# A change to a kernel

A Trainium2 kernel in Tile for eight cores. Each change is traced through the code before it is run; then its result is given, and at the end why.

## The inputs

From the reference program:

~~~python
kernel_name = 'mk_adj_preln_d4_adj_r2_586047'
~~~

The reference program's inputs, by name, type and shape, before any split over the cores:

~~~text
x: bfloat16 [4096, 128]
adj: bfloat16 [4096, 4096]
L0_gnn_weight: bfloat16 [128, 128]
L0_gnn_bias: bfloat16 [128]
L1_gnn_W: bfloat16 [128, 128]
L1_gnn_b: bfloat16 [128]
L2_gnn_W_in: bfloat16 [128, 128]
L2_gnn_W_out: bfloat16 [128, 128]
L3_gnn_W1: bfloat16 [128, 128]
L3_gnn_b1: bfloat16 [128]
L3_gnn_W2: bfloat16 [128, 128]
L3_gnn_b2: bfloat16 [128]
~~~

## The kernel

This version passes the check below. Parts that the changes do not touch are left out, as marked.

~~~python
import math
from contextlib import ExitStack
import numpy as np
import concourse.bass as bass
import concourse.tile as tile
from concourse import mybir
F32 = mybir.dt.float32
BF16 = mybir.dt.bfloat16
U32 = mybir.dt.uint32
ALU = mybir.AluOpType
ACT = mybir.ActivationFunctionType
AX = mybir.AxisListType
N_CORES = 8
N = 4096
F = 128
R = N // N_CORES
H = 2
T = 2
KT = N // 128
HR = R // H
# ... lines 21 to 24 left out
SMALL = 1e-3
LN_SHIFT = 36
U16 = mybir.dt.uint16
LNEXP = "natural_log_exp_and_others"
def input_shard_spec():
    return {"x": (("core_a", "core_b", "hbm"), None)}
def kernel(tc, ins, outs):
# ... lines 32 to 35 left out
    V, S, G, PE = nc.vector, nc.scalar, nc.gpsimd, nc.tensor
    with ExitStack() as st:
        st.enter_context(tc.manual_schedule(engines={mybir.EngineType.PE}))
        const = st.enter_context(tc.tile_pool(name="const", bufs=1))
        big = st.enter_context(tc.tile_pool(name="big", bufs=1))
        gat = st.enter_context(tc.tile_pool(name="gat", bufs=1))
        small = st.enter_context(tc.tile_pool(name="small", bufs=1))
        psum_cm = ExitStack()
        ps = psum_cm.enter_context(tc.tile_pool(name="ps", bufs=1, space=bass.MemoryType.PSUM))
        early = ExitStack()
        work = early.enter_context(tc.tile_pool(name="work", bufs=1))
        gearly = early.enter_context(tc.tile_pool(name="gearly", bufs=1))
        pid = nc.sync.partition_id()
        def acc_tile(cols, name):
            return ps.tile([128, cols], F32, name=name, tag="acc", bufs=3)
        def sm_tile(shape, dt, name):
            return ps.tile(shape, dt, name=name, tag="sm", bufs=3)
        def nosync(later, earlier):
            tc.add_manual_dep(
                later.ins, earlier.ins.name,
                mybir.DependencyInfo(mybir.DependencyClass.NoSync, mybir.DependencyReason.DATA), reason="table order",
            )
        xs = [const.tile([128, T, F], F32, name=f"xs{h}") for h in range(H)]
        x_bf = const.tile([128, H, T, F], BF16, name="x_bf")
# ... lines 60 to 66 left out
        S.dma_start(out=w["L0_gnn_weight"][:], in_=ins["L0_gnn_weight"][:, :])
        bias_b = const.tile([128, F], BF16, name="bias_b")
        S.dma_start(out=bias_b[:], in_=ins["L0_gnn_bias"][:].partition_broadcast(128))
        bias_c = const.tile([128, 1], BF16, name="bias_c")
        S.dma_start(out=bias_c[:], in_=ins["L0_gnn_bias"][:].unsqueeze(1))
        S.preload_act_table_set(LNEXP)
        stage_cm = tc.tile_pool(name="stage", bufs=1)
        stage = stage_cm.__enter__()
        a_nat = [stage.tile([128, H, T, 1024], BF16, name=f"a_nat{c}") for c in range(4)]
        for c in range(4):
            for h in range(H):
                nc.sync.dma_start(
                    out=a_nat[c][:, h],
                    in_=adj[bass.ds(pid * R + h * HR, HR), c * 1024 : (c + 1) * 1024].rearrange("(p t) k -> p t k", t=T),
                )
        for name in ("L1_gnn_W", "L2_gnn_W_in", "L2_gnn_W_out", "L3_gnn_W1", "L3_gnn_W2"):
            nc.sync.dma_start(out=w[name][:], in_=ins[name][:, :])
        b_l1 = const.tile([1, T, F], BF16, name="b_l1")
        for t in range(T):
            nc.sync.dma_start(out=b_l1[:, t], in_=ins["L1_gnn_b"][:].unsqueeze(0))
        b1c = const.tile([128, 1], BF16, name="b1c")
        nc.sync.dma_start(out=b1c[:], in_=ins["L3_gnn_b1"][:].unsqueeze(1))
        b2_b = const.tile([128, F], BF16, name="b2_b")
# ... lines 90 to 96 stand in the diff
        def column(value, name, parts=128, cols=1):
            c = const.tile([parts, cols], F32, name=name)
            G.memset(c[:], value)
            return c
# ... lines 101 to 115 stand in the diff
        GS = [128, N_CORES, T, F]
        g_xt, g_h1 = pair(gearly, GS, BF16, "g_xt"), pair(gearly, GS, BF16, "g_h1")
        g_x1, g_h2 = pair(gearly, GS, BF16, "g_x1"), pair(gearly, GS, BF16, "g_h2")
# ... lines 119 to 130 stand in the diff
        m_h2, m_hd, m_u = pair(gat, MS, BF16, "m_h2"), pair(gat, MS, BF16, "m_hd"), pair(gat, MS, BF16, "m_u")
# ... lines 132 to 147 stand in the diff
        def sm(name, cols):
            return small.tile([128, cols], F32, name=name)
        def vts(o, i, s1, op0, s2=None, op1=None):
            if op1 is None:
                return V.tensor_scalar(out=o, in0=i, scalar1=s1, scalar2=None, op0=op0)
            return V.tensor_scalar(out=o, in0=i, scalar1=s1, scalar2=s2, op0=op0, op1=op1)
        def power(dst, src, e, bias=0.0):
            first = S.activation(dst, src, ACT.Ln, bias=bias)
            return first, S.activation(dst, dst, ACT.Exp, scale=e)
        def ln_norm2(dst, src):
            return S.activation(dst, src, ACT.Ln, scale=float(2.0**LN_SHIFT))
        def norm_of(dst, lnv):
# ... lines 160 to 181 stand in the diff
            return lambda r, h, t: aT[:, r, h, t, rh * HR : (rh + 1) * HR]
        def half_pass(acc, g, rh, first=False, last=False, lo=0, hi=N_CORES * T):
            gt, h = g
            for i in range(lo, hi):
                r, t = divmod(i, T)
                PE.matmul(
                    acc, lhsT=gt[:, r, t], rhs=row_cols(rh)(r, h, t), start=first and i == 0,
                    stop=last and i == N_CORES * T - 1,
                )
        def both_halves(accs, g, h, first):
            ms = []
            for r in range(N_CORES):
                for t in range(T):
                    for rh in range(H):
                        ms.append(
                            PE.matmul(
                                accs[rh][:], lhsT=g[:, r, t], rhs=row_cols(rh)(r, h, t), start=first and r + t == 0,
                                stop=False,
                            )
                        )
            return ms[0]
        def big_pass(g, name, finish):
            accs = [acc_tile(HR, f"{name}{rh}") for rh in range(H)]
            both_halves(accs, g[0], 0, True)
            half_pass(accs[0][:], (g[1], 1), 0, last=True)
            half_pass(accs[1][:], (g[1], 1), 1, hi=8)
            finish(0, accs[0])
            half_pass(accs[1][:], (g[1], 1), 1, lo=8, last=True)
            finish(1, accs[1])
        def keep_warm(n):
            wt = acc_tile(512, f"warm{len(warmed)}")
            warmed.append(wt)
# ... lines 214 to 260 stand in the diff
        vts(hbc[:], bias_c[:], run[:], ALU.mult)
# ... lines 262 to 286 stand in the diff
        V.tensor_copy(wb[:], wb_ps[:, 0:1])
        transpose_rows(1)
        for i in range(HT):
            PE.matmul(wb_ps[:, 1 + i : 2 + i], lhsT=hT[:, i], rhs=wb[:], start=True, stop=True)
        mh = sm("mh", HT)
        V.tensor_copy(mh[:], wb_ps[:, 1:])
        def two_artanh_over(dst, q, clip, name):
            qq, l1, l2 = sm("qq_" + name, HT), sm("l1_" + name, HT), sm("l2_" + name, HT)
            vts(l2[:], q, SMALL, ALU.max, clip, ALU.min)
            S.activation(l1[:], l2[:], ACT.Ln, bias=1.0, scale=1.0)
            S.activation(l2[:], l2[:], ACT.Ln, bias=1.0, scale=-1.0)
            vts(qq[:], q, SMALL, ALU.max)
            V.reciprocal(qq[:], qq[:])
            V.tensor_sub(l1[:], l1[:], l2[:])
            V.tensor_mul(dst, l1[:], qq[:])
        def norm(dst, n2):
            vts(n2, n2, MIN_NORM2, ALU.max)
            ln_norm2(dst, n2)
            norm_of(dst, dst)
        kap, n2h, nh, n2m, nm = sm("kap", HT), sm("n2h", HT), sm("nh", HT), sm("n2m", HT), sm("nm", HT)
        junk = work.tile([128, F], F32, name="junk")
        for i in range(HT):
            S.activation(junk[:], h0[i // T][:, i % T], ACT.Square, accum_out=n2h[:, i : i + 1])
        norm(nh[:], n2h[:])
        two_artanh_over(kap[:], nh[:], ONE_MINUS, "x")
        vts(kap[:], kap[:], 0.5, ALU.mult)
# ... lines 313 to 326 stand in the diff
        V.tensor_mul(x2[:], x2[:], x2[:])
        V.tensor_mul(xy[:], rs[:], mh[:])
        vts(den[:], xy[:], 2.0, ALU.mult, 1.0, ALU.add)
        vts(cb[:], x2[:], -1.0, ALU.mult, 1.0, ALU.add)
        vts(ca[:], den[:], y2[:], ALU.add)
        V.scalar_tensor_tensor(out=den[:], in0=x2[:], scalar=y2[:], in1=den[:], op0=ALU.mult, op1=ALU.add)
        q1, q2, q3 = sm("q1", HT), sm("q2", HT), sm("q3", HT)
        V.tensor_mul(q2[:], cb[:], xy[:])
        V.tensor_mul(q1[:], ca[:], x2[:])
        V.tensor_mul(q3[:], cb[:], cb[:])
        V.scalar_tensor_tensor(out=q1[:], in0=q2[:], scalar=2.0, in1=q1[:], op0=ALU.mult, op1=ALU.add)
        V.tensor_mul(q1[:], q1[:], ca[:])
        V.scalar_tensor_tensor(out=q1[:], in0=q3[:], scalar=y2[:], in1=q1[:], op0=ALU.mult, op1=ALU.add)
        vts(q1[:], q1[:], MIN_NORM2, ALU.max)
        ln_norm2(q2[:], q1[:])
        norm_of(q2[:], q2[:])
        rden = sm("rden", HT)
        vts(den[:], den[:], 1e-15, ALU.max)
        V.reciprocal(rden[:], den[:])
        V.tensor_mul(q2[:], q2[:], rden[:])
        ff, al, be = sm("ff", HT), sm("al", HT), sm("be", HT)
        vts(rden[:], rden[:], 0.5, ALU.mult)
        V.tensor_mul(al[:], ca[:], rs[:])
        V.tensor_mul(al[:], al[:], rden[:])
        V.tensor_mul(be[:], cb[:], rden[:])
        two_artanh_over(ff[:], q2[:], MAXNORM, "p")
        V.tensor_mul(be[:], be[:], ff[:])
        V.tensor_mul(al[:], al[:], ff[:])
        tmp = work.tile([128, HT, F], F32, name="tmp")
        for h in range(H):
            for t in range(T):
                i = h * T + t
                S.mul(tmp[:, i], hb[:], be[:, i : i + 1])
                V.scalar_tensor_tensor(
                    out=m_xt[h][:, t], in0=mx[:, i], scalar=al[:, i : i + 1], in1=tmp[:, i], op0=ALU.mult, op1=ALU.add
                )
# ... lines 363 to 368 stand in the diff
        )
        def load_cols(rs_, after):
            for r in rs_:
                for h in range(H):
                    lo = r * R + h * HR
                    d = nc.sync.dma_start(
                        out=a_col[:, r, h], in_=adj[lo : lo + HR, bass.ds(pid * R, R)].rearrange("(p t) c -> p t c", t=T)
                    )
                    tc.add_manual_dep(
                        d.ins, after.ins.name,
# ... lines 379 to 397 stand in the diff
            for t in range(T):
                PE.matmul(nrm_ps[:, t : t + 1], lhsT=s2[:, t * 128 : (t + 1) * 128], rhs=ones_t[:, 0:1], start=True, stop=True)
            r_ps = sm_tile([128, T, 128], BF16, f"r_ps{h}")
            for t in range(T):
                PE.transpose(r_ps[:, t], rT[:, t * 128 : (t + 1) * 128], ident[:])
            for t in range(T):
                PE.matmul(nrm_ps[:, T + t : T + t + 1], lhsT=r2[:, t * 128 : (t + 1) * 128], rhs=ones_t[:, 0:1], start=True, stop=True)
            v2, lv = sm(f"v2{h}", 2 * T), sm(f"lv{h}", 2 * T)
            nr, gg, vn, cf = sm(f"nr{h}", T), sm(f"gg{h}", T), sm(f"vn{h}", T), sm(f"cf{h}", T)
            vts(v2[:], nrm_ps[:], MIN_NORM2, ALU.max)
            ln_norm2(lv[:], v2[:])
            inv_norm_of(gg[:], lv[:, 0:T])
            norm_of(nr[:], lv[:, T:])
            vts(gg[:], gg[:], ART_MAX, ALU.mult, 1.0, ALU.min)
            V.tensor_mul(vn[:], nr[:], gg[:])
            vts(vn[:], vn[:], SMALL, ALU.max)
            tanh_over(cf[:], vn[:], f"s{h}", T)
            V.tensor_mul(cf[:], cf[:], gg[:])
            for t in range(T):
                V.scalar_tensor_tensor(
                    out=xs[h][:, t], in0=r_ps[:, t], scalar=cf[:, t : t + 1], in1=xs[h][:, t], op0=ALU.mult, op1=ALU.add
                )
            last_lnexp.append(layernorm_relu(m_h1[h], h, f"a{h}")[1])
            gather(g_h1[h][:], m_h1[h][:], PTF)
        accs = [acc_tile(HR, f"s_acc{rh}") for rh in range(H)]
        load_cols(range(N_CORES), both_halves(accs, g_xt[0], 0, True))
        half_pass(accs[0][:], (g_xt[1], 1), 0, last=True)
        half_pass(accs[1][:], (g_xt[1], 1), 1, hi=8)
# ... lines 426 to 432 stand in the diff
                PE.matmul(
                    zz[h][:].rearrange("p t f -> p (t f)"), lhsT=ones_t[0:1, :], rhs=b_l1[:].rearrange("o t f -> o (t f)"),
                    start=True, stop=False,
                )
            return zz
        def l1_half(zz, acc, h, name):
            nT = work.tile([128, HR], BF16, name=f"nT{name}{h}")
# ... lines 440 to 449 stand in the diff
        silus = []
        zza = l1_bias("a")
        def finish_l1a(h, acc):
            l1_half(zza, acc, h, "a")
            silus.append(S.activation(m_x1[h][:], zza[h][:], ACT.Silu))
# ... lines 455 to 465 stand in the diff
            silus.append(S.activation(sl[h][:], zzb[h][:], ACT.Silu))
        big_pass(g_x1, "q_acc", finish_l1b)
        to_lnexp = S.preload_act_table_set(LNEXP)
        for i in silus:
            nosync(i, to_silu)
            nosync(to_lnexp, i)
        for h in range(H):
# ... lines 473 to 496 stand in the diff
        rdeg = const.tile([128, 2 * HT], F32, name="rdeg")
        vts(rdeg[:], deg[:], 0.0, ALU.is_le)
        V.tensor_max(rdeg[:], rdeg[:], deg[:])
# ... lines 500 to 533 stand in the diff
        for h in range(H):
            gather(hd_view[h], m_hd[h][:], PTF)
        early.close()
        work = st.enter_context(tc.tile_pool(name="work2", bufs=1))
        vpool = st.enter_context(tc.tile_pool(name="vpool", bufs=1))
        NCH, NBUF = 4, 3
        pk = [[vpool.tile([128, 4, HR], U32, name=f"pk{b}_{c}") for c in range(NCH)] for b in range(NBUF)]
        for b in range(NBUF):
            for c in range(NCH):
                ch, q = divmod(c, 2)
                G.iota(pk[b][c][:], pattern=[[R, 4], [1, HR]], base=q * 4 * R + ch * HR, channel_multiplier=0)
# ... lines 545 to 557 stand in the diff
            zT_ps = sm_tile([128, HR], F32, f"zT_ps{h}")
            PE.matmul(zT_ps[:], lhsT=w["L3_gnn_W1"][:], rhs=yT[:], start=True, stop=True)
            z1 = work.tile([128, HR], F32, name=f"z1{h}")
            S.activation(z1[:], zT_ps[:], ACT.Identity, bias=b1f[:])
            z1v = z1[:].rearrange("f (t p) -> f t p", t=T)
            V.scalar_tensor_tensor(
# ... lines 564 to 593 stand in the diff
        d2n = [const.tile([128, T], F32, name=f"d2n{h}") for h in range(H)]
        gr = [[vpool.tile([128, F], BF16, name=f"gr{i}_{j}") for j in range(4)] for i in range(HT)]
        def nearest(h):
            sv = s4[h]
            for t in range(T):
                words = mx8[h * T + t][:].bitcast(BF16)
                vts(sv[:, t], words[:, 1:8:2], -2.0, ALU.mult, 0.0, ALU.max)
            S.activation(sv[:], sv[:], ACT.Ln, bias=eps10[:])
            S.activation(sv[:], sv[:], ACT.Exp, scale=0.5)
            S.activation(sv[:], sv[:], ACT.Exp, scale=-0.5)
            deg2 = sm(f"deg2{h}", T)
            V.tensor_reduce(out=deg2[:], in_=sv[:], op=ALU.add, axis=AX.X)
            V.tensor_add(deg2[:], deg2[:], deg[:, h * T : (h + 1) * T])
            power(d2n[h][:], deg2[:], -0.5)
# ... lines 608 to 623 stand in the diff
                ch, q = divmod(c, 2)
                vps = ps2.tile([128, 4, HR], F32, name="vps", tag="vps", bufs=2)
                halves = [(vps[:, 2 * k : 2 * k + 2], slice(q * 4 + 2 * k, q * 4 + 2 * k + 2)) for k in range(2)]
                for o_, sl_ in halves:
                    PE.matmul(o_, lhsT=lh, rhs=g_z[ch][:, sl_], start=True, stop=False)
                for o_, sl_ in halves:
                    PE.matmul(o_, lhsT=sq_rows[:], rhs=g_sq[ch][:, sl_], start=False, stop=True)
# ... lines 631 to 668 stand in the diff
                for j in range(4):
                    if j % 2:
                        S.mul(dg[i][:, j], ident[:], cw[:, t, j : j + 1])
                    else:
                        vts(dg[i][:, j], ident[:], cw[:, t, j : j + 1], ALU.mult)
                for j in range(4):
                    PE.matmul(
                        o_ps[h][:, t * 128 : (t + 1) * 128], lhsT=gr[i][j][:], rhs=dg[i][:, j], start=False,
                        stop=(t == T - 1 and j == 3),
                    )
            oo = work.tile([128, HR], BF16, name=f"oo{h}")
            S.copy(oo[:], o_ps[h][:])
            f_ps = ps2.tile([128, T, F], F32, name="f_ps", tag="x", bufs=2)
            for t in range(T):
                PE.matmul(f_ps[:, t], lhsT=oo[:, t * 128 : (t + 1) * 128], rhs=w["L3_gnn_W2"][:], start=True, stop=True)
            for t in range(T):
                V.scalar_tensor_tensor(
                    out=m_out[h][:, t], in0=f_ps[:, t], scalar=d2n[h][:, t : t + 1], in1=xb[h][:, t], op0=ALU.mult, op1=ALU.add
                )
            gather(g_out[h][:], m_out[h][:], PTF)
# ... lines 689 to 692 left out
~~~

## The check

Each version is built for the chip and then run in the instruction-level simulator with its race detector on. The run must end, and the outputs must be finite and agree with the reference within bounds. A version can fail by a data race, a semaphore race, a deadlock, NaN or inf, wrong values, a read of memory that it has not written, or a refusal by the build. The simulator fills memory that was never written with NaN and refuses most reads of bytes that still belong to an earlier tile. Tile gives a tile its slot at its first write; tiles of one tag take their slots in the order in which the code first writes them, while other ready work may be reordered; a deadlock over slots is found when the kernel is built.

## Change 1, to the kernel above

~~~diff
--- before.py
+++ after.py
@@ -90,7 +90,9 @@
         nc.sync.dma_start(out=b2_b[:], in_=ins["L3_gnn_b2"][:].partition_broadcast(128))
         ident = const.tile([128, 128], BF16, name="ident")
         ones_t = const.tile([128, 128], BF16, name="ones_t")
+        wide = const.tile([128, 512], BF16, name="wide")
         G.memset(ones_t[:], 1.0)
+        V.memset(wide[:], 0.0)
         G.affine_select(
             out=ident[:], in_=ones_t[:], pattern=[[-1, 128]], compare_op=ALU.is_equal, fill=0.0, base=0, channel_multiplier=1
         )
@@ -101,15 +103,8 @@
         eps5 = column(1e-5, "eps5")
         half_up = column(0.5 * LN_SHIFT * math.log(2.0), "half_up")
         half_dn = column(-0.5 * LN_SHIFT * math.log(2.0), "half_dn")
-        one_f = column(1.0, "one_f", 1)
-        eps10 = column(1e-10, "eps10")
-        mh_row = column(-0.5, "mh_row", cols=3)
-        nsel1, nsel2 = column(-1.0, "nsel1", 3), column(-1.0, "nsel2", 3)
-        for i, c in enumerate((nsel1, nsel2)):
-            G.affine_select(
-                out=c[:], in_=c[:], pattern=[[0, 1]], compare_op=ALU.is_gt, fill=0.0, base=-i, channel_multiplier=1
-            )
         mask16 = const.tile([128, 16], BF16, name="mask16")
+        HT = H * T
         aT = big.tile([128, N_CORES, H, T, R], BF16, name="aT")
         def pair(pool, shape, dt, name):
             return [pool.tile(shape, dt, name=f"{name}{h}") for h in range(H)]
@@ -119,12 +114,6 @@
         g_hd, g_u, g_out = pair(gat, GS, BF16, "g_hd"), pair(gat, GS, BF16, "g_u"), pair(gat, GS, BF16, "g_out")
         g_z = pair(gat, [128, N_CORES, HR], BF16, "g_z")
         g_sq = pair(gat, [128, N_CORES, HR], BF16, "g_sq")
-        sq_rows = const.tile([128, 128], BF16, name="sq_rows")
-        G.affine_select(
-            out=sq_rows[:], in_=ones_t[:], pattern=[[0, 128]], compare_op=ALU.is_gt, fill=0.0, base=3, channel_multiplier=-1
-        )
-        for h in range(H):
-            G.memset(g_sq[h][:], 0.0)
         g_rho = gat.tile([128, N_CORES, H, HR], BF16, name="g_rho")
         MS = [128, T, F]
         m_xt, m_h1, m_x1 = pair(gat, MS, BF16, "m_xt"), pair(gat, MS, BF16, "m_h1"), pair(gat, MS, BF16, "m_x1")
@@ -132,16 +121,18 @@
         m_out = pair(gat, MS, BF16, "m_out")
         m_z, m_sq = pair(gat, [128, HR], BF16, "m_z"), pair(gat, [3, HR], BF16, "m_sq")
         m_rho = pair(gat, [128, HR], BF16, "m_rho")
+        m_cs = gat.tile([128, N_CORES, HT], F32, name="m_cs")
+        g_cs = gat.tile([128, N_CORES, HT], F32, name="g_cs")
         hd_view = [hd_dram[:, :].rearrange("(r h p t) f -> h p r t f", r=N_CORES, h=H, t=T)[h] for h in range(H)]
         dests = [b[:] for g in (g_xt, g_h1, g_x1, g_h2, g_hd, g_u, g_out, g_z) for b in g] + hd_view
-        dests += [g_rho[:, :, h] for h in range(H)] + [g_sq[h][0:3] for h in range(H)]
+        dests += [g_rho[:, :, h] for h in range(H)] + [g_sq[h][0:3] for h in range(H)] + [g_cs[:]]
         cc = st.enter_context(
             tc.collective(replica_groups=[list(range(N_CORES))], shared_outs=dests, sems=len(dests))
         )
         free_sems = list(cc.sems)
-        def gather(dst, src, pattern):
+        def gather(dst, src, pattern, how="repeat"):
             s = free_sems.pop(0)
-            inc = cc.remote_dma_broadcast_einops(dst, src, remote_sem=s, repeat=pattern)
+            inc = cc.remote_dma_broadcast_einops(dst, src, remote_sem=s, **{how: pattern})
             cc.wait_inc(s, inc, acquire=[dst])
         PTF = "R p t f -> S p R t f"
         PF = "R p f -> S p R f"
@@ -160,22 +151,23 @@
             return S.activation(dst, lnv, ACT.Exp, scale=0.5, bias=half_dn[:])
         def inv_norm_of(dst, lnv):
             return S.activation(dst, lnv, ACT.Exp, scale=-0.5, bias=half_up[:])
-        def layernorm_relu(dst, h, name, rscale=None):
+        def layernorm_relu(dst, h, name, rscale=None, src=None):
+            src = xs[h][:] if src is None else src
             bn = work.tile([128, T, 6], F32, name="bn" + name)
             mv = work.tile([128, T, 2], F32, name="mv" + name)
             rstd = work.tile([128, T], F32, name="rstd" + name)
             nb = work.tile([128, T], F32, name="nb" + name)
             for t in range(T):
-                V.bn_stats(out=bn[:, t], in_=xs[h][:, t])
+                V.bn_stats(out=bn[:, t], in_=src[:, t])
             for t in range(T):
                 V.bn_aggr(out=mv[:, t], in_=bn[:, t])
             ends = power(rstd[:], mv[:, :, 1], -0.5, bias=eps5[:])
             if rscale is not None:
                 V.tensor_mul(rstd[:], rstd[:], rscale)
             V.scalar_tensor_tensor(out=nb[:], in0=mv[:, :, 0], scalar=-1.0, in1=rstd[:], op0=ALU.mult, op1=ALU.mult)
-            S.activation(dst[:, 0], xs[h][:, 0], ACT.Relu, bias=nb[:, 0:1], scale=rstd[:, 0:1])
+            S.activation(dst[:, 0], src[:, 0], ACT.Relu, bias=nb[:, 0:1], scale=rstd[:, 0:1])
             nrm = work.tile([128, F], BF16, name="nrm" + name)
-            vts(nrm[:], xs[h][:, 1], rstd[:, 1:2], ALU.mult, nb[:, 1:2], ALU.add)
+            vts(nrm[:], src[:, 1], rstd[:, 1:2], ALU.mult, nb[:, 1:2], ALU.add)
             vts(dst[:, 1], nrm[:], 0.0, ALU.max)
             return ends
         def row_cols(rh):
@@ -214,47 +206,42 @@
             for _ in range(n):
                 PE.matmul(wt[:], lhsT=ones_t[:], rhs=wide[:], start=True, stop=True)
         warmed = []
-        wide = const.tile([128, 512], BF16, name="wide")
-        G.memset(wide[:], 0.0)
-        for h in range(H):
-            V.tensor_copy(xs[h][:], x_bf[:, h])
+        for h in range(H):
+            G.tensor_copy(xs[h][:], x_bf[:, h])
         h0 = pair(work, [128, T, F], BF16, "h0")
         for h in range(H):
-            layernorm_relu(h0[h], h, f"x{h}")
+            layernorm_relu(h0[h], h, f"x{h}", src=x_bf[:, h])
         def tanh_over(dst, q, name, cols):
             e, rq = sm("te_" + name, cols), sm("tr_" + name, cols)
-            S.activation(e[:], q, ACT.Exp, scale=2.0)
+            S.activation(e[:], q, ACT.Exp, scale=-2.0)
             V.reciprocal(rq[:], q)
             vts(e[:], e[:], 1.0, ALU.add)
             V.reciprocal(e[:], e[:])
-            vts(e[:], e[:], -2.0, ALU.mult, 1.0, ALU.add)
+            vts(e[:], e[:], 2.0, ALU.mult, -1.0, ALU.add)
             V.scalar_tensor_tensor(out=dst, in0=e[:], scalar=MAXNORM, in1=rq[:], op0=ALU.min, op1=ALU.mult)
         w0T_ps = sm_tile([128, 128], BF16, "w0T_ps")
-        keep_warm(3)
+        keep_warm(2)
         PE.transpose(w0T_ps[:], w["L0_gnn_weight"][:], ident[:])
         w0T = const.tile([128, F], BF16, name="w0T")
         V.tensor_copy(w0T[:], w0T_ps[:])
-        keep_warm(6)
-        HT = H * T
+        keep_warm(5)
         hT_ps = sm_tile([128, HT, 128], BF16, "hT_ps")
         hT = work.tile([128, HT, 128], BF16, name="hT")
         for h in range(H):
             for t in range(T):
                 PE.transpose(hT_ps[:, h * T + t], h0[h][:, t], ident[:])
             V.tensor_copy(hT[:, h * T : (h + 1) * T], hT_ps[:, h * T : (h + 1) * T])
-        keep_warm(3)
-        un2, un, run, rq, y2 = sm("un2", 1), sm("un", 1), sm("run", 1), sm("rq", 1), sm("y2", 1)
+        mx = sm_tile([128, HT, F], F32, "mx")
+        for i in range(HT):
+            PE.matmul(mx[:, i], lhsT=hT[:, i], rhs=w0T[:], start=True, stop=True)
+        un2, un, run, y2 = sm("un2", 1), sm("un", 1), sm("run", 1), sm("y2", 1)
         bsq = small.tile([128, F], F32, name="bsq")
         S.activation(bsq[:], bias_b[:], ACT.Square, accum_out=un2[:])
         vts(un2[:], un2[:], MIN_NORM2, ALU.max)
         ln_norm2(un[:], un2[:])
         norm_of(un[:], un[:])
-        vts(rq[:], un[:], SMALL, ALU.max)
-        vts(un[:], rq[:], 30.0, ALU.min)
+        vts(un[:], un[:], SMALL, ALU.max)
         tanh_over(run[:], un[:], "b", 1)
-        V.reciprocal(rq[:], rq[:])
-        V.tensor_mul(run[:], run[:], un[:])
-        V.tensor_mul(run[:], run[:], rq[:])
         hb = const.tile([128, F], F32, name="hb")
         vts(hb[:], bias_b[:], run[:], ALU.mult)
         hbc = const.tile([128, 1], BF16, name="hbc")
@@ -262,25 +249,27 @@
         V.tensor_mul(y2[:], run[:], run[:])
         V.tensor_mul(y2[:], y2[:], un2[:])
         n_pt = []
+        cs_ps = acc_tile(KT, "cs_ps")
         def transpose_rows(r):
             sv = a_nat[r // 2][:, :, :, (r % 2) * R : (r % 2 + 1) * R].rearrange("p i j (h k s) -> p (i j) h k s", h=H, s=T)
             for h in range(H):
-                tag, bufs = ("pt", 2) if len(n_pt) % 5 < 2 else ("acc", 3)
+                tag, bufs = ("pt", 2) if len(n_pt) % 4 < 2 else ("acc", 3)
                 n_pt.append(h)
                 pt = ps.tile([128, T, HT, 128], BF16, name="pt", tag=tag, bufs=bufs)
                 for t in range(T):
+                    k = (r * H + h) * T + t
                     for i in range(HT):
                         PE.transpose(pt[:, t, i], sv[:, i, h, :, t], ident[:])
+                        PE.matmul(
+                            cs_ps[:, k : k + 1], lhsT=sv[:, i, h, :, t], rhs=ones_t[:, 0:1], start=(i == 0), stop=(i == HT - 1)
+                        )
                 dst = aT[:, r, h].rearrange("p k (i q) -> p k i q", i=HT)
-                if r == 0 or (r >= 5 and h == 0):
+                if r >= 5 or (r == 0 and h == 0):
                     V.tensor_copy(dst, pt[:])
                 else:
                     for t in range(T):
                         S.copy(dst[:, t], pt[:, t])
         transpose_rows(0)
-        mx = sm_tile([128, HT, F], F32, "mx")
-        for i in range(HT):
-            PE.matmul(mx[:, i], lhsT=hT[:, i], rhs=w0T[:], start=True, stop=True)
         wb_ps = sm_tile([128, 1 + HT], F32, "wb_ps")
         PE.matmul(wb_ps[:, 0:1], lhsT=w["L0_gnn_weight"][:], rhs=hbc[:], start=True, stop=True)
         wb = small.tile([128, 1], BF16, name="wb")
@@ -313,14 +302,10 @@
         for i in range(HT):
             S.activation(junk[:], mx[:, i], ACT.Square, accum_out=n2m[:, i : i + 1])
         norm(nm[:], n2m[:])
-        arg, rca, rs = sm("arg", HT), sm("rca", HT), sm("rs", HT)
-        V.tensor_mul(rca[:], kap[:], nm[:])
-        vts(arg[:], rca[:], SMALL, ALU.max, 30.0, ALU.min)
-        vts(rca[:], rca[:], SMALL, ALU.max)
+        arg, rs = sm("arg", HT), sm("rs", HT)
+        V.tensor_mul(arg[:], kap[:], nm[:])
+        vts(arg[:], arg[:], SMALL, ALU.max)
         tanh_over(rs[:], arg[:], "m", HT)
-        V.reciprocal(rca[:], rca[:])
-        V.tensor_mul(kap[:], kap[:], arg[:])
-        V.tensor_mul(kap[:], kap[:], rca[:])
         V.tensor_mul(rs[:], rs[:], kap[:])
         x2, xy, ca, cb, den = sm("x2", HT), sm("xy", HT), sm("ca", HT), sm("cb", HT), sm("den", HT)
         V.tensor_mul(x2[:], rs[:], nm[:])
@@ -363,6 +348,7 @@
             gather(g_xt[h][:], m_xt[h][:], PTF)
         for r in range(2, N_CORES):
             transpose_rows(r)
+        V.tensor_copy(m_cs[:], cs_ps[:].rearrange("p (r k) -> p r k", r=N_CORES))
         stage_cm.__exit__(None, None, None)
         a_col = early.enter_context(tc.tile_pool(name="acol", bufs=1)).tile(
             [128, N_CORES, H, T, R], BF16, name="a_col"
@@ -379,19 +365,33 @@
                         mybir.DependencyInfo(mybir.DependencyClass.Sync, mybir.DependencyReason.DATA),
                         reason="after the gather",
                     )
+        sq_rows = const.tile([128, 128], BF16, name="sq_rows")
+        G.affine_select(
+            out=sq_rows[:], in_=ones_t[:], pattern=[[0, 128]], compare_op=ALU.is_gt, fill=0.0, base=3, channel_multiplier=-1
+        )
+        for h in range(H):
+            G.memset(g_sq[h][:], 0.0)
+        one_f = column(1.0, "one_f", 1)
+        eps10 = column(1e-10, "eps10")
+        mh_row = column(-0.5, "mh_row", cols=3)
+        nsel1, nsel2 = column(-1.0, "nsel1", 3), column(-1.0, "nsel2", 3)
+        for i, c in enumerate((nsel1, nsel2)):
+            G.affine_select(
+                out=c[:], in_=c[:], pattern=[[0, 1]], compare_op=ALU.is_gt, fill=0.0, base=-i, channel_multiplier=1
+            )
         rsum_ps = ps.tile([128, 512], F32, name="rsum_ps", tag="pt", bufs=2)
-        csum_ps = ps.tile([128, 512], F32, name="csum_ps", tag="pt", bufs=2)
         def sums(dst, src, lo, hi):
             for k in range(lo, hi):
                 r, h, t = k // 4, (k // 2) % 2, k % 2
                 PE.matmul(dst[:], lhsT=ones_t[:], rhs=src[:, r, h, t], start=(k == 0), stop=(k == KT - 1))
-        sums(rsum_ps, aT, 0, 8)
         last_lnexp = []
         def finish_l0(h, acc):
+            sT = work.tile([128, HR], BF16, name=f"sT{h}")
+            S.copy(sT[:], acc[:])
+            rT = work.tile([128, HR], BF16, name=f"rT{h}")
+            vts(rT[:], sT[:], 0.0, ALU.max)
             s2 = work.tile([128, HR], BF16, name=f"s2{h}")
-            S.activation(s2[:], acc[:], ACT.Square)
-            rT = work.tile([128, HR], BF16, name=f"rT{h}")
-            vts(rT[:], acc[:], 0.0, ALU.max)
+            V.tensor_tensor(out=s2[:], in0=sT[:], in1=sT[:], op=ALU.mult)
             r2 = work.tile([128, HR], BF16, name=f"r2{h}")
             V.tensor_tensor(out=r2[:], in0=rT[:], in1=rT[:], op=ALU.mult)
             nrm_ps = sm_tile([128, 2 * T], F32, f"nrm_ps{h}")
@@ -426,7 +426,8 @@
         finish_l0(0, accs[0])
         half_pass(accs[1][:], (g_xt[1], 1), 1, lo=8, last=True)
         finish_l0(1, accs[1])
-        sums(rsum_ps, aT, 8, KT)
+        gather(g_cs[:], m_cs[:], "R p S k -> S p R k", "rearrange")
+        sums(rsum_ps, aT, 0, 22)
         def l1_bias(name):
             zz = [sm_tile([128, T, F], F32, f"zz{name}{h}") for h in range(H)]
             for h in range(H):
@@ -440,10 +441,6 @@
             V.tensor_copy(nT[:], acc[:])
             for t in range(T):
                 PE.matmul(zz[h][:, t], lhsT=nT[:, t * 128 : (t + 1) * 128], rhs=w["L1_gnn_W"][:], start=False, stop=(t == T - 1))
-        rsum_b = const.tile([1, 512], F32, name="rsum_b")
-        V.tensor_copy(rsum_b[:], rsum_ps[0:1, :])
-        d_b = const.tile([128, 512], F32, name="d_b")
-        last_lnexp += power(d_b[:], rsum_ps[:], -0.5)
         to_silu = S.preload_act_table_set("silu_and_others")
         for i in last_lnexp:
             nosync(to_silu, i)
@@ -455,11 +452,6 @@
             gather(g_x1[h][:], m_x1[h][:], PTF)
         big_pass(g_h1, "n_acc", finish_l1a)
         zzb = l1_bias("b")
-        deg_ps = sm_tile([128, 2 * HT], F32, "deg_ps")
-        for i in range(HT):
-            h, t = divmod(i, T)
-            PE.matmul(deg_ps[:, i : i + 1], lhsT=rsum_b[0:1, i * 128 : (i + 1) * 128], rhs=one_f[:], start=True, stop=True)
-        sums(csum_ps, a_col, 0, 6)
         sl = pair(work, [128, T, F], F32, "sl")
         def finish_l1b(h, acc):
             l1_half(zzb, acc, h, "b")
@@ -473,24 +465,31 @@
             V.tensor_add(xs[h][:], xs[h][:], sl[h][:])
             nosync(layernorm_relu(m_h2[h], h, f"b{h}")[0], to_lnexp)
             gather(g_h2[h][:], m_h2[h][:], PTF)
-        sums(csum_ps, a_col, 6, KT)
-        csum_b = const.tile([1, 512], F32, name="csum_b")
-        V.tensor_copy(csum_b[:], csum_ps[0:1, :])
+        sums(rsum_ps, aT, 22, KT)
+        keep_warm(6)
+        rsum_b = const.tile([1, 512], F32, name="rsum_b")
+        V.tensor_copy(rsum_b[:], rsum_ps[0:1, :])
+        d_b = const.tile([128, 512], F32, name="d_b")
+        for i in power(d_b[:], rsum_ps[:], -0.5):
+            nosync(i, to_lnexp)
+        deg = const.tile([128, 2 * HT], F32, name="deg")
+        V.tensor_reduce(out=deg[:, HT:], in_=g_cs[:].rearrange("p r k -> p k r"), op=ALU.add, axis=AX.X)
+        o_acc = acc_tile(512, "o_acc")
         i_acc = [acc_tile(HR, f"i_acc{rh}") for rh in range(H)]
-        o_acc = acc_tile(512, "o_acc")
-        for r in range(N_CORES):
-            for t in range(T):
-                for rh in range(H):
-                    PE.matmul(i_acc[rh][:], lhsT=g_h2[0][:, r, t], rhs=row_cols(rh)(r, 0, t), start=(r + t == 0), stop=False)
-                PE.matmul(o_acc[:], lhsT=g_h2[0][:, r, t], rhs=a_col[:, r, 0, t], start=(r + t == 0), stop=False)
-        for i in range(HT):
-            h, t = divmod(i, T)
-            PE.matmul(
-                deg_ps[:, HT + i : HT + i + 1], lhsT=csum_b[:].rearrange("o (h p t) -> o h t p", h=H, t=T)[:, h, t],
-                rhs=one_f[:], start=True, stop=True,
-            )
-        deg = const.tile([128, 2 * HT], F32, name="deg")
-        V.tensor_copy(deg[:], deg_ps[:])
+        for h in range(H):
+            for i in range(N_CORES * T):
+                r, t = divmod(i, T)
+                PE.matmul(
+                    o_acc[:], lhsT=g_h2[h][:, r, t], rhs=a_col[:, r, h, t], start=(h + i == 0),
+                    stop=(h == 1 and i == N_CORES * T - 1),
+                )
+            if h == 0:
+                deg_ps = sm_tile([128, HT], F32, "deg_ps")
+                for i in range(HT):
+                    PE.matmul(
+                        deg_ps[:, i : i + 1], lhsT=rsum_b[0:1, i * 128 : (i + 1) * 128], rhs=one_f[:], start=True, stop=True
+                    )
+        V.tensor_copy(deg[:, 0:HT], deg_ps[:])
         d_nat = const.tile([128, HT], F32, name="d_nat")
         for i in power(d_nat[:], deg[:, 0:HT], -0.5):
             nosync(i, to_lnexp)
@@ -500,34 +499,35 @@
         V.reciprocal(rdeg[:], rdeg[:])
         rd_nat = const.tile([128, HT], F32, name="rd_nat")
         V.reciprocal(rd_nat[:], d_nat[:])
-        for r in range(N_CORES):
-            for t in range(T):
-                PE.matmul(o_acc[:], lhsT=g_h2[1][:, r, t], rhs=a_col[:, r, 1, t], start=False, stop=(r == 7 and t == T - 1))
         oT = work.tile([128, 512], BF16, name="oT")
         V.tensor_copy(oT[:], o_acc[:])
         oTv = oT[:].rearrange("f (h p t) -> f h t p", h=H, t=T)
+        both_halves(i_acc, g_h2[0], 0, True)
+        pout, pin = [None] * H, [None] * H
+        def l2_add(h, src, i0):
+            for t in range(T):
+                i = i0 + h * T + t
+                last = V.scalar_tensor_tensor(
+                    out=xs[h][:, t], in0=src[:, t], scalar=rdeg[:, i : i + 1], in1=xs[h][:, t], op0=ALU.mult, op1=ALU.add
+                )
+            return last
+        for h in range(H):
+            pout[h] = sm_tile([128, T, F], F32, f"pout{h}")
+            for t in range(T):
+                PE.matmul(pout[h][:, t], lhsT=oTv[:, h, t], rhs=w["L2_gnn_W_out"][:], start=True, stop=True)
+            l2_add(h, pout[h], HT)
         half_pass(i_acc[0][:], (g_h2[1], 1), 0, last=True)
         iT = pair(work, [128, HR], BF16, "iT")
         S.copy(iT[0][:], i_acc[0][:])
-        half_pass(i_acc[1][:], (g_h2[1], 1), 1, hi=8)
-        pout, pin = [None] * H, [None] * H
-        for h in range(H):
-            pout[h] = sm_tile([128, T, F], F32, f"pout{h}")
-            for t in range(T):
-                PE.matmul(pout[h][:, t], lhsT=oTv[:, h, t], rhs=w["L2_gnn_W_out"][:], start=True, stop=True)
+        half_pass(i_acc[1][:], (g_h2[1], 1), 1, hi=6)
         for h in range(H):
             pin[h] = sm_tile([128, T, F], F32, f"pin{h}")
             for t in range(T):
                 PE.matmul(pin[h][:, t], lhsT=iT[h][:, t * 128 : (t + 1) * 128], rhs=w["L2_gnn_W_in"][:], start=True, stop=True)
             if h == 0:
-                half_pass(i_acc[1][:], (g_h2[1], 1), 1, lo=8, last=True)
-                V.tensor_copy(iT[1][:], i_acc[1][:])
-            for src, i0 in ((pout[h], HT), (pin[h], 0)):
-                for t in range(T):
-                    i = i0 + h * T + t
-                    V.scalar_tensor_tensor(
-                        out=xs[h][:, t], in0=src[:, t], scalar=rdeg[:, i : i + 1], in1=xs[h][:, t], op0=ALU.mult, op1=ALU.add
-                    )
+                half_pass(i_acc[1][:], (g_h2[1], 1), 1, lo=6, last=True)
+                S.copy(iT[1][:], i_acc[1][:])
+            last_add = l2_add(h, pin[h], 0)
             layernorm_relu(m_hd[h], h, f"c{h}", rscale=d_nat[:, h * T : (h + 1) * T])
             gather(g_hd[h][:], m_hd[h][:], PTF)
         keep_warm(12)
@@ -545,13 +545,15 @@
         xb = [work.tile([128, T, F], F32, name=f"xb{h}") for h in range(H)]
         for h in range(H):
             G.tensor_tensor(out=xb[h][:], in0=xs[h][:], in1=b2_b[:].unsqueeze(1).to_broadcast([128, T, F]), op=ALU.add)
-        idx16 = const.tile([128, 4 * HT + 1], U16, name="idx16")
-        G.memset(idx16[:, 4 * HT :], 0)
+        idx16 = [const.tile([128, 4 * T + 1], U16, name=f"idx16_{h}") for h in range(H)]
+        for h in range(H):
+            G.memset(idx16[h][:, 4 * T :], 0)
         with nc.allow_low_precision("a column of the identity's blocks holds a single one"):
-            V.tensor_reduce(out=mask16[:], in_=ident[:].rearrange("p (g q) -> p q g", q=16), op=ALU.add, axis=AX.X)
+            mk = V.tensor_reduce(out=mask16[:], in_=ident[:].rearrange("p (g q) -> p q g", q=16), op=ALU.add, axis=AX.X)
+        nosync(mk, last_add)
         b1f = const.tile([128, 1], F32, name="b1f")
         G.tensor_copy(b1f[:], b1c[:])
-        own_sq = const.tile([128, HT], F32, name="own_sq")
+        own_sq = [const.tile([128, T], F32, name=f"own_sq{h}") for h in range(H)]
         def finish_l3(h, acc):
             yT = work.tile([128, HR], BF16, name=f"yT{h}")
             V.tensor_tensor(out=yT[:], in0=acc[:], in1=d_b[:, h * HR : (h + 1) * HR], op=ALU.mult)
@@ -564,30 +566,49 @@
                 out=m_z[h][:].rearrange("f (p t) -> f t p", t=T), in0=z1v, scalar=0.1, in1=z1v, op0=ALU.mult, op1=ALU.max
             )
             gather(g_z[h][:], m_z[h][:], PF)
-        big_pass(g_hd, "y_acc", finish_l3)
-        for h in range(H):
+        sq_ps = [None] * H
+        def square_rows(h):
             zsq = work.tile([128, HR], F32, name=f"zsq{h}")
-            V.tensor_tensor(out=zsq[:], in0=m_z[h][:], in1=m_z[h][:], op=ALU.mult)
-            sq_ps = sm_tile([3, HR], F32, f"sq_ps{h}")
-            PE.matmul(sq_ps[:], lhsT=mh_row[:], rhs=zsq[:], start=True, stop=True)
+            S.activation(zsq[:], m_z[h][:], ACT.Square)
+            sq_ps[h] = sm_tile([3, HR], F32, f"sq_ps{h}")
+            PE.matmul(sq_ps[h][:], lhsT=mh_row[:], rhs=zsq[:], start=True, stop=True)
+        accs = [acc_tile(HR, f"y_acc{rh}") for rh in range(H)]
+        both_halves(accs, g_hd[0], 0, True)
+        half_pass(accs[0][:], (g_hd[1], 1), 0, last=True)
+        half_pass(accs[1][:], (g_hd[1], 1), 1, hi=5)
+        finish_l3(0, accs[0])
+        half_pass(accs[1][:], (g_hd[1], 1), 1, lo=5, last=True)
+        keep_warm(1)
+        square_rows(0)
+        finish_l3(1, accs[1])
+        keep_warm(3)
+        square_rows(1)
+        keep_warm(4)
+        def near(e, o, i):
+            return S.copy(o, i) if e else V.tensor_copy(o, i)
+        for h in range(H):
             hi = work.tile([3, HR], BF16, name=f"hi{h}")
             left = work.tile([3, HR], F32, name=f"left{h}")
-            S.copy(hi[:], sq_ps[:])
-            V.scalar_tensor_tensor(out=left[:], in0=hi[:], scalar=nsel1[:], in1=sq_ps[:], op0=ALU.mult, op1=ALU.add)
-            S.copy(hi[:], left[:])
+            near(h, hi[:], sq_ps[h][:])
+            V.scalar_tensor_tensor(out=left[:], in0=hi[:], scalar=nsel1[:], in1=sq_ps[h][:], op0=ALU.mult, op1=ALU.add)
+            near(h, hi[:], left[:])
             V.scalar_tensor_tensor(out=m_sq[h][:], in0=hi[:], scalar=nsel2[:], in1=left[:], op0=ALU.mult, op1=ALU.add)
             gather(g_sq[h][0:3], m_sq[h][:], PF)
-        keep_warm(8)
-        own_ps = sm_tile([128, HT], F32, "own_ps")
-        for i in range(HT):
-            h, t = divmod(i, T)
-            PE.matmul(
-                own_ps[:, i : i + 1], lhsT=m_sq[h][:].rearrange("o (p t) -> o t p", t=T)[:, t], rhs=ones_t[0:3, 0:1],
-                start=True, stop=True,
-            )
-        vts(own_sq[:], own_ps[:], 1.0 + 2.0**-21, ALU.mult)
         psum_cm.close()
         ps2 = st.enter_context(tc.tile_pool(name="ps2", bufs=1, space=bass.MemoryType.PSUM))
+        def own_squares(h):
+            own_ps = ps2.tile([128, T], F32, name=f"own_ps{h}", tag="x", bufs=2)
+            for t in range(T):
+                PE.matmul(
+                    own_ps[:, t : t + 1], lhsT=m_sq[h][:].rearrange("o (p t) -> o t p", t=T)[:, t], rhs=ones_t[0:3, 0:1],
+                    start=True, stop=True,
+                )
+            vts(own_sq[h][:], own_ps[:], 1.0 + 2.0**-21, ALU.mult)
+        def keep_warm2(n):
+            wt = ps2.tile([128, 512], F32, name=f"warm2_{len(warmed)}", tag="x", bufs=2)
+            warmed.append(wt)
+            for _ in range(n):
+                PE.matmul(wt[:], lhsT=ones_t[:], rhs=wide[:], start=True, stop=True)
         mx8 = [const.tile([128, 8], F32, name=f"mx8_{i}") for i in range(HT)]
         idx = [const.tile([128, 4], U32, name=f"idx{i}") for i in range(HT)]
         s4 = [const.tile([128, T, 4], F32, name=f"s4_{h}") for h in range(H)]
@@ -608,16 +629,21 @@
             ra = sm(f"ra{h}", T)
             V.tensor_mul(ra[:], d2n[h][:], rd_nat[:, h * T : (h + 1) * T])
             rdg = work.tile([128, T, 128], BF16, name=f"rdg{h}")
-            for t in range(T):
-                S.mul(rdg[:, t], ident[:], ra[:, t : t + 1])
+            S.mul(rdg[:, 0], ident[:], ra[:, 0:1])
+            vts(rdg[:, 1], ident[:], ra[:, 1:2], ALU.mult)
+            for t in range(T):
+                vts(m_u[h][:, t], m_hd[h][:, t], ra[:, t : t + 1], ALU.mult)
+            return rdg
+        def send_scaled(h, rdg):
             rho_ps = ps2.tile([128, T, 128], F32, name="rho_ps", tag="x", bufs=2)
             PE.matmul(rho_ps[:].rearrange("p t q -> p (t q)"), lhsT=ones_t[:], rhs=rdg[:].rearrange("p t q -> p (t q)"), start=True, stop=True)
             S.copy(m_rho[h][:].rearrange("m (p t) -> m t p", t=T), rho_ps[:])
             gather(g_rho[:, :, h], m_rho[h][:], PF)
-            for t in range(T):
-                vts(m_u[h][:, t], m_hd[h][:, t], ra[:, t : t + 1], ALU.mult)
             gather(g_u[h][:], m_u[h][:], PTF)
+        o_ps = [ps2.tile([128, HR], F32, name=f"o_ps{h}", tag="o", bufs=2) for h in range(H)]
         for i in range(HT):
+            if i % T == 0:
+                own_squares(i // T)
             lh = m_z[i // T][:].rearrange("f (p t) -> f t p", t=T)[:, i % T]
             cand = work.tile([128, NCH, 8], F32, name=f"cand{i}")
             for c in range(NCH):
@@ -631,38 +657,45 @@
                 words = pk[i % NBUF][c]
                 S.activation(
                     words[:].bitcast(BF16).rearrange("p c (n w) -> p c n w", w=2)[:, :, :, 1], vps[:], ACT.Identity,
-                    bias=own_sq[:, i : i + 1],
+                    bias=own_sq[i // T][:, i % T : i % T + 1],
                 )
                 V.max(out=cand[:, c], in_=words[:].bitcast(F32).rearrange("p c n -> p (c n)"))
             V.max(out=mx8[i][:], in_=cand[:].rearrange("p a e -> p (a e)"))
             low = mx8[i][:].bitcast(U16)[:, 0:8:2]
             V.tensor_copy(idx[i][:], low)
-            V.tensor_copy(idx16[:, 4 * i : 4 * i + 4], low)
+            V.tensor_copy(idx16[i // T][:, 4 * (i % T) : 4 * (i % T) + 4], low)
             for j in range(4):
                 G.indirect_dma_start(
                     out=gr[i][j][:], out_offset=None, in_=hd_dram[:, :],
                     in_offset=bass.IndirectOffsetOnAxis(ap=idx[i][:, j : j + 1], axis=0),
                 )
-            if i % T == T - 1:
-                nearest(i // T)
-        NI = 4 * HT * 16
-        rg = work.tile([128, NI + 2], BF16, name="rg")
-        G.indirect_copy(rg[:], g_rho[:].rearrange("p r h n -> p (r h n)"), idx16[:], i_know_this_is_slow=True)
-        rm = work.tile([128, 4 * HT, 16], BF16, name="rm")
-        V.tensor_tensor(
-            out=rm[:], in0=rg[:, 0:NI].rearrange("p (s q) -> p s q", q=16),
-            in1=mask16[:].unsqueeze(1).to_broadcast([128, 4 * HT, 16]), op=ALU.mult,
-        )
-        rho4 = work.tile([128, 4 * HT], F32, name="rho4")
-        V.tensor_reduce(out=rho4[:], in_=rm[:], op=ALU.add, axis=AX.X)
-        o_ps = [ps2.tile([128, HR], F32, name=f"o_ps{h}", tag="o", bufs=2) for h in range(H)]
-        both_halves(o_ps, g_u[0], 0, True)
-        both_halves(o_ps, g_u[1], 1, False)
+            if i == T - 1:
+                rdg0 = nearest(0)
+            elif i == T:
+                send_scaled(0, rdg0)
+            elif i == HT - 1:
+                both_halves(o_ps, g_u[0], 0, True)
+                keep_warm2(8)
+                send_scaled(1, nearest(1))
+                keep_warm2(6)
+                both_halves(o_ps, g_u[1], 1, False)
+        NI = 4 * T * 16
+        rho4 = []
+        for h in range(H):
+            rg = work.tile([128, NI + 4], BF16, name=f"rg{h}")
+            G.indirect_copy(rg[:], g_rho[:].rearrange("p r h n -> p (r h n)"), idx16[h][:], i_know_this_is_slow=True)
+            rm = work.tile([128, 4 * T, 16], BF16, name=f"rm{h}")
+            V.tensor_tensor(
+                out=rm[:], in0=rg[:, 0:NI].rearrange("p (s q) -> p s q", q=16),
+                in1=mask16[:].unsqueeze(1).to_broadcast([128, 4 * T, 16]), op=ALU.mult,
+            )
+            rho4.append(work.tile([128, T, 4], F32, name=f"rho4_{h}"))
+            V.tensor_reduce(out=rho4[h][:].rearrange("p t j -> p (t j)"), in_=rm[:], op=ALU.add, axis=AX.X)
         dg = [vpool.tile([128, 4, 128], BF16, name=f"dg{i}") for i in range(HT)]
         for h in range(H):
             cw = work.tile([128, T, 4], F32, name=f"cw{h}")
             V.tensor_tensor(
-                out=cw[:], in0=s4[h][:], in1=rho4[:].rearrange("p (i j) -> p i j", j=4)[:, h * T : (h + 1) * T], op=ALU.mult
+                out=cw[:], in0=s4[h][:], in1=rho4[h][:], op=ALU.mult
             )
             for t in range(T):
                 i = h * T + t
~~~

### Trace

1. Inventory, in diff order.
- `wide` is allocated early and zeroed by `V.memset`. `one_f`, `eps10`, `mh_row`, `nsel1/2`, `sq_rows` and the `g_sq` memsets move below the `load_cols` definition. `HT` moves up.
- `m_cs`, `g_cs` [128,8,4] F32 are new; `g_cs[:]` joins `dests`; `gather` gains `how`.
- `layernorm_relu` gains `src`. `xs` is copied on GpSimd. `tanh_over` uses scale -2. The 30.0 clips go.
- `mx` moves before `transpose_rows`. `cs_ps` is a new `acc` tile; `pt` alternates tags by 4.
- `csum_ps` goes; `rsum_ps` is summed as 0..22 and 22..32; `finish_l0` squares through `sT`.
- Layer 2 becomes `o_acc` first, then `i_acc`. `deg_ps` shrinks to 4 columns.
- `idx16`, `own_sq`, `rho4` are split per `h`; `own_ps`, `warm2_*` use tag `x` of `ps2`; `g_u` passes move into the distance loop.

2. Names before use. `m_cs` needs `HT`, and `HT = H * T` stands just after `mask16`. `keep_warm` reads `wide`, zeroed far above. `one_f` is first read at `deg_ps`, `eps10` in `nearest`, `mh_row` in `square_rows`, `sq_rows` in the distance loop: all below the new writes. The removed `rq` and `rca` have no printed later reader; `tanh_over` owns its own `rq`.

3. Tanh. With e = exp(-2q), 2/(1+e)-1 is tanh q. Can large q overflow without the clip at 30? exp(-2q) tends to 0, so the result tends to 1 and `ALU.min` with `MAXNORM` applies. Old `rs` was tanh(c)/c·kap·c/max(q,SMALL); new is tanh(q)/q·kap with q≥SMALL. Equal. The same cancellation gives `run`.

4. `cs_ps` slots. Tag `acc` has 3 slots. First writes: warm0, warm1, `cs_ps` (inside the first `pt`), then `pt` n=2,3, 6,7, 10,11, 14,15. Is a third slot needed while `cs_ps` lives? It lives until `V.tensor_copy(m_cs[:], ...)` after r=7, leaving two slots for two `acc` `pt` tiles per four; each is freed by its copy into `aT`, which depends on nothing later. Slots come from a free pool, so a long-lived tile does not block rotation. `s_acc0/1` come after and need only those two, or the slot freed by the copy. No cycle.

5. `cs_ps` accumulation. k=(r·2+h)·2+t: first 0, for r=3,h=1,t=0 it is 14, last 31 of KT=32. Each column takes i=0..3 with `start=(i == 0)`. Does the start on column k+1 spoil column k? The Trainium skill's PSUM page says the first matmul clears bits over the whole bank, not data; column k is complete by then and its data stays. The interleaved bf16 transposes clear bits too, but in the `pt` bank. No other group is open in the `cs_ps` bank.

6. Meaning of the exchange. `lhsT=sv[:, i, h, :, t]` contracts own rows, so output partition p is the sum of column r·512+h·256+2p+t over 128 rows; four i cover all 512. "R p S k -> S p R k" hands slice S to core S, filed under source R. Reducing over r gives own columns at (p, h·2+t), which is the layout the old `"o (h p t) -> o h t p"` produced. `dests` grew with the extra gather, so `free_sems` has one for it. Whether the call takes `rearrange` as a keyword is not printed.

7. The moved `g_sq` memset. It is now issued after the collective opens, and peers write `g_sq[h][0:3]`. Can a peer's write precede it? On GpSimd the memsets come before `one_f`'s in code; `deg_ps` waits for `one_f`, then `d_nat`, `m_hd`, and `g_hd`. A peer's `m_sq` needs `m_z`, which needs `g_hd` from every core. Thus a peer's send follows the local memset provided GpSimd keeps these independent memsets in code order; nothing they depend on holds them back. This is the riskiest ordering, and this chain covers it.

8. `sm` tag. Order: w0T, hT, mx, wb: wb takes w0T's freed slot. Later zzb1 takes the slot that zza0's Silu frees. Then deg_ps, pout0, pout1 fill three; pin0 needs `deg_ps` released by `V.tensor_copy(deg[:, 0:HT], ...)`, pin1 needs pout0 released by `l2_add(0, pout...)`, which needs `rdeg`. Neither depends on pin. Near the end zT0, sq0, zT1, sq1: sq1 takes zT0's slot after `z1`. Fine.

9. `acc` in layer 2: `o_acc`, `i_acc0`, `i_acc1` in first-write order match the PE order, after `keep_warm(6)`'s tile. `o_acc` starts at h+i==0 and ends at h=1, i=15. `i_acc` starts in `both_halves`; `half_pass` of [1] runs i=0..5, then 6..15 with `stop`. `iT[1]` is copied inside the h==0 trip, before pin1 reads it.

10. `rsum_ps`: k=0 starts, 21 ends the first part, 22..31 follow; the other `pt` slot is unused, and warm tiles are in `acc`. `d_b` is written before `finish_l3` reads it; its Ln and Exp are pinned behind `to_lnexp`.

11. `ps2` banks: vps 2×4096 B = 4, x 2, o 2: 8 in all. Tag `x` order: own0, own1, rho0, warm, rho1, warm, f, f, each freed by its reader or last matmul. PE at i=3 waits for `g_u[0]`, sent after PE's rho0 matmul at the end of i=2 on every core. No circular wait. `nearest(0)` at i=1 has `mx8[0..1]`; `rdg0` is carried to i=2.

12. `idx16[h]` has 9 columns: 8 written by `4 * (i % T)`, the ninth zeroed. `rg` has 128+4=132 elements; 9×16=144 indices cover it. `rho4[h]` column 4t+j matches `s4[h]`. `g_rho` is complete, since both `send_scaled` calls precede the `indirect_copy`. Any length rule behind the +4 is something the Trainium skill does not say.

13. Operands: every added PSUM read is by ScalarE or VectorE, with at most one PSUM tensor; GpSimd's new copy is SBUF to SBUF. `sT` rounds to bf16 before squaring, an error far averaged out in the norm. Space growth: `sT` 2×512 B, `m_cs`/`g_cs` 128 B each; small.

14. Weighing: no fault is certain. The riskiest new access is the late `g_sq` memset against peers' writes, closed by `rhs=one_f[:]` in the `deg_ps` matmul, on which `g_hd` depends. Remaining doubt is the unseen `rearrange` keyword and `indirect_copy` lengths. The forecast is that the version should pass.

Verdict before the run: it passes the check (chance of passing: 77 in 100).

### Result

The version failed with a data race.

~~~text
concourse.bass_interp.WorkerRaceCondition: Worker process crashed during simulation: 1 (exit code 1), 2 (exit code 1), 3 (exit code 1), 4 (exit code 1), 5 (exit code 1), 6 (exit code 1), 7 (exit code 1), 8 (exit code 1)
Worker 1 raised bass_rust.RaceCondition: Multi-core race on g_sq0_192: prior op issued by core 0, current op issued by core 1 (detected on core 0)
WRITE(g_sq0_192) without proper synchronization with prior op WRITE(g_sq0_192) which is core 0 Pool instruction #21, but this WRITE is only synchronized with core 0 Pool instructions through #19.
Prior Instruction I-724 :  PL Memset wait:S[DMAHOSTGEN0_88]>=16 out=[dt.bfloat16@g_sq0_192_set:[[2048, 128], [1, 2048]]] mode=Const constant=0  layer=timed_kernel
Current Instruction I-1535 :  PL RemoteDMABroadcastHostgenTriggerAnt wait:S[DVE_88]>=192 out=[dt.bfloat16@g_sq0_192_set:[[2048, 3], [1, 2048]]] in=[dt.bfloat16@m_sq0_211_set:[[256, 3], [1, 256]]] contiguous_bytes=512 remote_sem=116 remote_sem_name=collective_15_88 local_sem_update=SyncUpdate(sync_type='semaphore', id=124, ant_name='DMAHOSTGEN0_88', update_mode='sem-add-imm', update_value=16, update_reg=None) src_stride_d=0 src_stride_i=262144 src_stride_j=0 dst_stride_s=512 dst_stride_i=262144 dst_stride_j=0 dim_i=3 dim_j=1 dst_shared=False cce=0 cce_dtype=0 replica_group_size=8 port_peer_only [cut]
Prior Instruction Traceback:
File "kernel.py", line 373, in kernel
G.memset(g_sq[h][:], 0.0)
Current Instruction Traceback:
File "kernel.py", line 596, in kernel
gather(g_sq[h][0:3], m_sq[h][:], PF)
File "kernel.py", line 135, in gather
inc = cc.remote_dma_broadcast_einops(dst, src, remote_sem=s, **{how: pattern})
~~~

## Trying a fix

Step 7 of the trace names this fault: core 1's send into `g_sq0` on core 0 is ordered only behind Pool instructions through #19, while core 0's memset is #21. Its `one_f` chain fails because Tile may place independent Pool memsets out of code order. A repair needs the clears before the collective opens, their passing position.

~~~diff
--- before.py
+++ after.py
@@ -115,4 +115,6 @@
         g_z = pair(gat, [128, N_CORES, HR], BF16, "g_z")
         g_sq = pair(gat, [128, N_CORES, HR], BF16, "g_sq")
+        for h in range(H):
+            G.memset(g_sq[h][:], 0.0)
         g_rho = gat.tile([128, N_CORES, H, HR], BF16, name="g_rho")
         MS = [128, T, F]
@@ -370,6 +372,4 @@
             out=sq_rows[:], in_=ones_t[:], pattern=[[0, 128]], compare_op=ALU.is_gt, fill=0.0, base=3, channel_multiplier=-1
         )
-        for h in range(H):
-            G.memset(g_sq[h][:], 0.0)
         one_f = column(1.0, "one_f", 1)
         eps10 = column(1e-10, "eps10")
~~~

Both `g_sq` clears again precede `tc.collective`, exactly where the passing kernel has them, so peers' writes should be ordered after them. `g_cs` and the other destinations have no late local clear. No tile, count or byte is added, and the other moved constants stay late because only their own core reads them. The remaining risk is a fault hidden behind the race, in the split `indirect_copy` or the new `ps2` order; it looks smaller than even. Chance of passing: 80 in 100.

The patched version passed the check.

The run confirms that the clears, put back above `tc.collective`, end the race; the patched version was not run on a chip. The patch cures the fault and gives up only the clears' later place; `sq_rows` and the other constants stay late. Where `one_f` fell in the queue is not printed, but its chain reaches core 1's send, which is ordered only behind Pool instructions through #19; so its memset must have been placed before the clear, #21. The try's "needs" is too strict: a dependency of class `Sync`, like the one in `load_cols`, from each late clear to an instruction whose result `g_hd` carries to every peer would also give the order. That was not run.

## Why change 1 failed

A peer's write into a shared buffer must be ordered after this core's own earlier write to it; the race message states that rule for `g_sq0`. `acquire=[dst]` makes only this core's later accesses wait and does nothing for a peer's send. Before the change the memsets stood above the collective's opening. Likely that opening orders these memsets ahead of the peers' sends; the printed code does not show how.

On a chip the memset would run long before the peers' layer-3 sends, which follow `g_hd` from every core, so only the checker objects.

The trace in hindsight. Step 7 asked the right question about the right pair and closed it wrongly. It took code order on Pool for granted, though PE alone is under `manual_schedule` and other ready work may be reordered. It added that "nothing they depend on holds them back", which the message refutes: the memset carries `wait:S[DMAHOSTGEN0_88]>=16`, a semaphore that the printed send instruction raises by 16.

The printed hunk showed the danger: memsets taken from above `tc.collective(...)` to below it, with no instruction making a peer's send depend on them.

Step 12 reads "`g_rho` is complete, since both `send_scaled` calls precede"; issuing a send does not complete the gather. What closes it is `acquire=[dst]` in `gather`.

Step 14 named this access as the riskiest, yet let the `one_f` chain decide. The patched version passed with the other changes of the diff in place, so the doubts of step 14 about the `rearrange` keyword and the `indirect_copy` lengths came to nothing in this check.

To carry over. When the initialisation of a buffer that peers write moves below the opening of the collective, look for a dependency that carries that very write to every sender; code order on Pool, where Pool is not under `manual_schedule`, does not count as one, because Tile may place the write after the instruction that is waited for.
